# Reordered start-up: TensorE warm-up transposes, a later turn of the vector rows, and query constants and weight folds interleaved with the row transposes

A Trainium2 kernel in raw Bass, reviewed for correctness before it was run.

## The reference

~~~python
import numpy as np
import jax
import jax.numpy as jnp
def _softmax(x, axis=-1):
    return jax.nn.softmax(x, axis=axis)
def _gelu(x):
    return jax.nn.gelu(x, approximate=True)
def _silu(x):
    return jax.nn.silu(x)
def _sigmoid(x):
    return jax.nn.sigmoid(x)
def _layernorm(x, axis=-1, eps=1e-05):
    m = jnp.mean(x, axis=axis, keepdims=True)
    v = jnp.var(x, axis=axis, keepdims=True)
    return (x - m) / jnp.sqrt(v + eps)
def _scatter_add(tgt, idx, src, axis=0):
    return tgt.at[idx].add(src)
def _segment_sum(src, seg, n):
    return jax.ops.segment_sum(src, seg, n)
kernel_name = 'mk_perceiver_d1_seqx_r2_9a9650'
def setup_inputs(seed: int=0):
    np.random.seed(seed)
    _w = jnp.asarray
    def _rec_inputs():
        import jax
        import jax.numpy as jnp
        _rk = jax.random.key(seed)
        x = -0.0003929 + 0.9999 * jax.random.normal(jax.random.fold_in(_rk, 1), (16, 64, 512), jnp.float32)
        _lenS = 64 - jax.random.randint(jax.random.fold_in(_rk, 7), (16,), 0, max(1, 64 // 4) + 1, jnp.int32)
        _lenS2 = 1601 - jax.random.randint(jax.random.fold_in(_rk, 8), (16,), 0, max(1, 1601 // 4) + 1, jnp.int32)
        _ctx_768P = jax.random.normal(jax.random.fold_in(_rk, 11), (16, 16, 384), jnp.float32)
        _ctx_768c = jax.random.dirichlet(jax.random.fold_in(_rk, 511), 0.3 * jnp.ones((16,), jnp.float32), (16, 1601))
        _ctx_768t = jnp.einsum('bsk,bkd->bsd', _ctx_768c, _ctx_768P)
        _ctx_768t = _ctx_768t * jax.lax.rsqrt(jnp.mean(jnp.square(_ctx_768t)) + 1e-12) * 0.953939
        ctx_768 = -7.36909e-05 + 0.999899 * (_ctx_768t + 0.3 * jax.random.normal(jax.random.fold_in(_rk, 611), (16, 1601, 384), jnp.float32))
        return (x, ctx_768)
    x, ctx_768 = _rec_inputs()
    def _L0_xattn_setup():
        import jax, jax.numpy as jnp
        import numpy as np
        EPS = 1e-05
        def layernorm(x, g, b):
            mu = jnp.mean(x, axis=-1, keepdims=True)
            var = jnp.mean(jnp.square(x - mu), axis=-1, keepdims=True)
            return (x - mu) * jax.lax.rsqrt(var + EPS) * g + b
        key = jax.random.key(seed)
        ks = jax.random.split(key, 12)
        B, L1, L2 = (8, 1024, 1024)
        D1, D2, E = (512, 384, 512)
        s1, s2, se = (D1 ** (-0.5), D2 ** (-0.5), E ** (-0.5))
        return {'modality1': jax.random.normal(ks[0], (B, L1, D1), jnp.float32), 'modality2': jax.random.normal(ks[1], (B, L2, D2), jnp.float32), 'ln1_g': jnp.ones((D1,), jnp.float32), 'ln1_b': jnp.zeros((D1,), jnp.float32), 'ln2_g': jnp.ones((D2,), jnp.float32), 'ln2_b': jnp.zeros((D2,), jnp.float32), 'Wq': jax.random.normal(ks[2], (D1, E), jnp.float32) * s1, 'bq': jax.random.normal(ks[3], (E,), jnp.float32) * 0.01, 'Wk': jax.random.normal(ks[4], (D2, E), jnp.float32) * s2, 'bk': jax.random.normal(ks[5], (E,), jnp.float32) * 0.01, 'Wv': jax.random.normal(ks[6], (D2, E), jnp.float32) * s2, 'bv': jax.random.normal(ks[7], (E,), jnp.float32) * 0.01, 'Wo': jax.random.normal(ks[8], (E, D1), jnp.float32) * se, 'bo': jax.random.normal(ks[9], (D1,), jnp.float32) * 0.01}
    _L0_xattn_all = _L0_xattn_setup()
    _L0_xattn_in = {k: v for k, v in _L0_xattn_all.items() if k in ('ln1_g', 'ln1_b', 'ln2_g', 'ln2_b', 'Wq', 'bq', 'Wk', 'bk', 'Wv', 'bv', 'Wo', 'bo')}
    del _L0_xattn_all
    def _L0_attn_setup():
        import jax, jax.numpy as jnp
        import numpy as np
        import math
        B, L, HID, H = (4, 512, 512, 16)
        DH = HID // H
        MAX_SEQ = 512
        key = jax.random.key(seed)
        ks = jax.random.split(key, 6)
        s = 0.02
        return {'x': jax.random.normal(ks[0], (B, L, HID), jnp.float32), 'Wq': jax.random.normal(ks[1], (HID, HID), jnp.float32) * s, 'bq': jnp.zeros((HID,), jnp.float32), 'Wk': jax.random.normal(ks[2], (HID, HID), jnp.float32) * s, 'bk': jnp.zeros((HID,), jnp.float32), 'Wv': jax.random.normal(ks[3], (HID, HID), jnp.float32) * s, 'bv': jnp.zeros((HID,), jnp.float32), 'Wo': jax.random.normal(ks[4], (HID, HID), jnp.float32) * s, 'bo': jnp.zeros((HID,), jnp.float32), 'rel_emb': jax.random.normal(ks[5], (2 * MAX_SEQ - 1, DH), jnp.float32) * s}
    _L0_attn_all = _L0_attn_setup()
    _L0_attn_in = {k: v for k, v in _L0_attn_all.items() if k in ('Wq', 'bq', 'Wk', 'bk', 'Wv', 'bv', 'Wo', 'bo', 'rel_emb')}
    del _L0_attn_all
    def _L0_ffn_setup():
        import jax, jax.numpy as jnp
        import numpy as np
        EMB = 512
        FF = 4 * EMB
        def _ternary(w):
            scale = jnp.maximum(jnp.mean(jnp.abs(w)), 1e-08)
            w_t = jnp.clip(jnp.round(w / scale), -1.0, 1.0)
            return w + jax.lax.stop_gradient(w_t - w)
        key = jax.random.key(seed)
        kx, k1, k2, kb1, kb2 = jax.random.split(key, 5)
        x = jax.random.normal(kx, (4, 1024, EMB), dtype=jnp.float32)
        lim1 = 1.0 / np.sqrt(EMB)
        lim2 = 1.0 / np.sqrt(FF)
        W1 = jax.random.uniform(k1, (FF, EMB), jnp.float32, -lim1, lim1)
        b1 = jax.random.uniform(kb1, (FF,), jnp.float32, -lim1, lim1)
        W2 = jax.random.uniform(k2, (EMB, FF), jnp.float32, -lim2, lim2)
        b2 = jax.random.uniform(kb2, (EMB,), jnp.float32, -lim2, lim2)
        return {'x': x, 'W1': W1, 'b1': b1, 'W2': W2, 'b2': b2}
    _L0_ffn_all = _L0_ffn_setup()
    _L0_ffn_in = {k: v for k, v in _L0_ffn_all.items() if k in ('W1', 'b1', 'W2', 'b2')}
    del _L0_ffn_all
    return {'x': x, 'ctx_768': ctx_768, 'L0_xattn_ln1_g': _L0_xattn_in['ln1_g'], 'L0_xattn_ln1_b': _L0_xattn_in['ln1_b'], 'L0_xattn_ln2_g': _L0_xattn_in['ln2_g'], 'L0_xattn_ln2_b': _L0_xattn_in['ln2_b'], 'L0_xattn_Wq': _L0_xattn_in['Wq'], 'L0_xattn_bq': _L0_xattn_in['bq'], 'L0_xattn_Wk': _L0_xattn_in['Wk'], 'L0_xattn_bk': _L0_xattn_in['bk'], 'L0_xattn_Wv': _L0_xattn_in['Wv'], 'L0_xattn_bv': _L0_xattn_in['bv'], 'L0_xattn_Wo': _L0_xattn_in['Wo'], 'L0_xattn_bo': _L0_xattn_in['bo'], 'L0_attn_Wq': _L0_attn_in['Wq'], 'L0_attn_bq': _L0_attn_in['bq'], 'L0_attn_Wk': _L0_attn_in['Wk'], 'L0_attn_bk': _L0_attn_in['bk'], 'L0_attn_Wv': _L0_attn_in['Wv'], 'L0_attn_bv': _L0_attn_in['bv'], 'L0_attn_Wo': _L0_attn_in['Wo'], 'L0_attn_bo': _L0_attn_in['bo'], 'L0_attn_rel_emb': _L0_attn_in['rel_emb'], 'L0_ffn_W1': _L0_ffn_in['W1'], 'L0_ffn_b1': _L0_ffn_in['b1'], 'L0_ffn_W2': _L0_ffn_in['W2'], 'L0_ffn_b2': _L0_ffn_in['b2']}
def reference(x, ctx_768, L0_xattn_ln1_g, L0_xattn_ln1_b, L0_xattn_ln2_g, L0_xattn_ln2_b, L0_xattn_Wq, L0_xattn_bq, L0_xattn_Wk, L0_xattn_bk, L0_xattn_Wv, L0_xattn_bv, L0_xattn_Wo, L0_xattn_bo, L0_attn_Wq, L0_attn_bq, L0_attn_Wk, L0_attn_bk, L0_attn_Wv, L0_attn_bv, L0_attn_Wo, L0_attn_bo, L0_attn_rel_emb, L0_ffn_W1, L0_ffn_b1, L0_ffn_W2, L0_ffn_b2):
    import jax
    import jax.numpy as jnp
    def _L0_xattn_ref(modality1, modality2, ln1_g, ln1_b, ln2_g, ln2_b, Wq, bq, Wk, bk, Wv, bv, Wo, bo):
        import jax, jax.numpy as jnp
        import numpy as np
        EPS = 1e-05
        def layernorm(x, g, b):
            mu = jnp.mean(x, axis=-1, keepdims=True)
            var = jnp.mean(jnp.square(x - mu), axis=-1, keepdims=True)
            return (x - mu) * jax.lax.rsqrt(var + EPS) * g + b
        E = Wq.shape[1]
        scaling = E ** (-0.5)
        x1 = layernorm(modality1, ln1_g, ln1_b)
        x2 = layernorm(modality2, ln2_g, ln2_b)
        q = x1 @ Wq + bq
        k = x2 @ Wk + bk
        v = x2 @ Wv + bv
        scores = jnp.einsum('bqe,bke->bqk', q, k) * scaling
        attn = jax.nn.softmax(scores, axis=-1)
        ctx = jnp.einsum('bqk,bke->bqe', attn, v)
        return ctx @ Wo + bo
    def _L0_attn_ref(x, Wq, bq, Wk, bk, Wv, bv, Wo, bo, rel_emb):
        import jax, jax.numpy as jnp
        import numpy as np
        import math
        B, L, HID, H = (4, 512, 512, 16)
        DH = HID // H
        MAX_SEQ = 512
        b, l, hid = x.shape
        dh = rel_emb.shape[1]
        h = hid // dh
        max_seq = (rel_emb.shape[0] + 1) // 2
        def heads(y):
            return y.reshape(b, l, h, dh).transpose(0, 2, 1, 3)
        q = heads(x @ Wq + bq)
        k = heads(x @ Wk + bk)
        v = heads(x @ Wv + bv)
        scores = jnp.einsum('bhid,bhjd->bhij', q, k) / math.sqrt(dh)
        scores = jnp.clip(scores, -100000.0, 100000.0)
        pos_idx = jnp.arange(l)[:, None] - jnp.arange(l)[None, :] + max_seq - 1
        rel_pos = rel_emb[pos_idx]
        scores = scores + jnp.einsum('bhid,ijd->bhij', q, rel_pos)
        attn = jax.nn.softmax(scores, axis=-1)
        attn = attn / (attn.sum(axis=-1, keepdims=True) + 1e-08)
        ctx = jnp.einsum('bhij,bhjd->bhid', attn, v)
        ctx = ctx.transpose(0, 2, 1, 3).reshape(b, l, hid)
        return ctx @ Wo + bo
    def _L0_ffn_ref(x, W1, b1, W2, b2):
        import jax, jax.numpy as jnp
        import numpy as np
        EMB = 512
        FF = 4 * EMB
        def _ternary(w):
            scale = jnp.maximum(jnp.mean(jnp.abs(w)), 1e-08)
            w_t = jnp.clip(jnp.round(w / scale), -1.0, 1.0)
            return w + jax.lax.stop_gradient(w_t - w)
        h = jnp.einsum('bsd,fd->bsf', x, _ternary(W1)) + b1
        h = jax.nn.gelu(h, approximate=False)
        out = jnp.einsum('bsf,df->bsd', h, _ternary(W2)) + b2
        return out
    x = x + _L0_xattn_ref(_layernorm(x, axis=-1), ctx_768, L0_xattn_ln1_g, L0_xattn_ln1_b, L0_xattn_ln2_g, L0_xattn_ln2_b, L0_xattn_Wq, L0_xattn_bq, L0_xattn_Wk, L0_xattn_bk, L0_xattn_Wv, L0_xattn_bv, L0_xattn_Wo, L0_xattn_bo)
    x = x + _L0_attn_ref(_layernorm(x, axis=-1), L0_attn_Wq, L0_attn_bq, L0_attn_Wk, L0_attn_bk, L0_attn_Wv, L0_attn_bv, L0_attn_Wo, L0_attn_bo, L0_attn_rel_emb)
    x = x + _L0_ffn_ref(_layernorm(x, axis=-1), L0_ffn_W1, L0_ffn_b1, L0_ffn_W2, L0_ffn_b2)
    return x
_drawn_inputs = setup_inputs
def setup_inputs(seed=0):
    import zlib
    import numpy as np
    out = dict(_drawn_inputs(seed))
    spreads = {'L0_xattn_ln1_g': (1.0, 0.2),
     'L0_xattn_ln1_b': (0.0, 0.621),
     'L0_xattn_ln2_g': (1.0, 0.2),
     'L0_xattn_ln2_b': (0.0, 0.1),
     'L0_attn_bq': (0.0, 0.8),
     'L0_attn_bk': (0.0, 2.0),
     'L0_attn_bv': (0.0, 0.1),
     'L0_attn_bo': (0.0, 0.1)}
    factors = {'L0_xattn_bq': 37.261,
     'L0_xattn_bk': 64.0,
     'L0_xattn_bv': 7.594,
     'L0_xattn_bo': 7.241,
     'L0_attn_Wq': 8.0,
     'L0_attn_Wk': 8.0,
     'L0_attn_rel_emb': 8.0,
     'L0_ffn_b1': 50.597,
     'L0_ffn_b2': 64.0}
    for name, (base, spread) in spreads.items():
        noise = np.random.default_rng([zlib.crc32(name.encode()), seed]).standard_normal(out[name].shape)
        drawn = base * np.exp(spread * noise) if base else spread * noise
        out[name] = jnp.asarray(drawn.astype(out[name].dtype))
    for name, factor in factors.items():
        out[name] = (out[name] * factor).astype(out[name].dtype)
    return out
~~~

## The kernel before

This version passed the check below.

Parts that the change does not touch are left out, as marked.

~~~python
from contextlib import ExitStack
import concourse.bass as bass
from concourse import mybir
F32 = mybir.dt.float32
F16 = mybir.dt.float16
BF16 = mybir.dt.bfloat16
ALU = mybir.AluOpType
ACT = mybir.ActivationFunctionType
AX = mybir.AxisListType
P = 128
def build_program(nc, A, out):
    B, L, D = A["x"].shape
    _, S, DC = A["ctx_768"].shape
    E = A["L0_xattn_Wq"].shape[1]
    ROWS = B * L
    NT = ROWS // P
    KD, KC, KE = D // P, DC // P, E // P
    FT = S // P
    TAIL = S - FT * P
    NJ = FT + 1
    NP = B // 2
    CH = 4
    NCH = (NJ + CH - 1) // CH
    NL = (NJ + 1) // 2
    LEAD = 5
    NK = FT * P + TAIL
    SCALE = float(E) ** -0.5
    EPS = 1e-5
    ctx = ExitStack()
    with ctx:
        def sb(name, shape, dt=F32):
            return ctx.enter_context(nc.sbuf_tensor(name, shape, dt))
        def sem(name):
            return ctx.enter_context(nc.semaphore(name))
        bank = [ctx.enter_context(nc.psum_tensor(f"bank{i}", [P, 512], F32)) for i in range(2)]
        s_ps = ctx.enter_context(nc.psum_tensor("s_ps", [P, 2048], F32))
        scores_ps = [s_ps[:, 0:1024], s_ps[:, 1024:2048]]
        u_ps = ctx.enter_context(nc.psum_tensor("u_ps", [P, 512], F32))
        max_ps = ctx.enter_context(nc.psum_tensor("max_ps", [P, 512], F32))
        ones_f = sb("ones_f", [P, P])
        ident_f = sb("ident_f", [P, P])
        ident_h = sb("ident_h", [P, P], F16)
        minus_half = sb("minus_half", [P, 16])
        x_sb = sb("x_sb", [P, NT, D])
        VEC = {}
        rows = 0
        for key, n in (("xattn_ln1_g", KD), ("xattn_ln1_b", KD), ("xattn_bq", KE), ("xattn_bk", KE),
                       ("xattn_ln2_g", KC), ("xattn_ln2_b", KC), ("xattn_bv", KE), ("attn_bq", KD),
                       ("attn_bk", KD), ("ffn_b1", A["L0_ffn_b1"].shape[0] // P)):
            VEC[key] = (rows, n)
            rows += n
        NVEC = rows
        vec = sb("vec", [P, NVEC])
        vec_s = sb("vec_s", [P, NVEC])
        def cols(key, c):
            return vec_s[:, VEC[key][0] + c:VEC[key][0] + c + 1]
        def col(key, c):
            return vec[:, VEC[key][0] + c:VEC[key][0] + c + 1]
        yT_all = sb("yT_all", [P, KD, ROWS])
        cT = yT_all[:, 0:KC, :]
        t_vec = sb("t_vec", [P, KE])
        u_const = sb("u_const", [P, KC])
        c_const = sb("c_const", [P, 1])
        cq = sb("cq", [P, NT])
        sv_vec = sb("sv_vec", [P, KE])
        AREA = 174 * 1024 - 64
        area = sb("area", [P, AREA // 4])
        def carve(at, shape, dt=F32):
# ... lines 69 to 74 left out
            v = v if dt == F32 else v.bitcast(dt)
            if len(shape) > 2:
                letters = "abcde"[:len(shape) - 1]
                v = v.rearrange(f"p ({' '.join(letters)}) -> p {' '.join(letters)}", **{l: n for l, n in zip(letters[1:], shape[2:])})
            return v, at + (size + 3) // 4 * 4
# ... lines 80 to 82 left out
        wqT, at = carve(at, [P, KE, D])
        wkT, at = carve(at, [P, KE, DC + 1])
        wqk, at = carve(at, [P, KD, DC + 1])
        xwo, _ = carve(0, [P, KE, D])
        xwv, _ = carve(KD * E * 4, [P, KC, E])
        wvT, _ = carve((KD + KC) * E * 4, [P, KE, DC])
        DENSE_KEPT = at
        vec_rows, _ = carve(at, [NVEC, P])
        xwvo, at = carve(at, [P, KC, D])
        ln_st, ln_at = carve(at, [P, NT, 6])
# ... lines 93 to 97 left out
        F = A["L0_ffn_b1"].shape[0]
        KF = F // P
        H = D // A["L0_attn_rel_emb"].shape[1]
        DH = D // H
        HC = P // DH
        HP = H // 2
        REL = 2 * L
        MAXP = (A["L0_attn_rel_emb"].shape[0] + 1) // 2
# ... lines 106 to 112 left out
        DENSE_BIG = at
        WPIECE = 4 * F // 4
# ... lines 115 to 120 left out
        a_sb, at = carve(at, [P, KC, ROWS])
        raw = pair([P, 2, NJ, DC])
        y, _ = carve(at - 2 * NJ * DC * 4, [P, NT, D])
        xT = pair([P, 2, KC, CH * P])
        yw, _ = carve(at - 2 * KC * CH * P * 4, [P, D])
        pb, at = carve(at, [P, NK])
        NS = 2 * NJ
# ... lines 128 to 140 left out
        NSLOT = ROWS // P
# ... lines 142 to 145 left out
        awo, at = carve(at, [P, KD, D])
        cnat, at = carve(at, [P, DC])
        assert at <= DENSE_KEPT
        at = DENSE_BIG
# ... lines 150 to 184 left out
        WSUM, WSCALE, WTHR, WNTHR, BMAX, FS, FINV, BEXP = 56, 28, 30, 32, 39, 40, 41, 42
        ksc = sm(48, KD)
        skew = nc.dram_tensor("skew", (P, H * REL), F32, kind="Internal").ap()
        ws, wr, ww = bank[0], bank[1], max_ps
        hbank = [s_ps[:, 512 * i:512 * (i + 1)] for i in range(HC)]
        gbank = [scores_ps[1][:, 0:512], scores_ps[1][:, 512:1024]]
        names = []
        names += ("consts_ready ident_ready padding_set vec_loaded vec_turned vec_ready wq_loaded "
                    "wk_loaded xvo_loaded").split()
        names += ("ln_stat ln_aggr ln_var ln_rstd ln_done xT_ready yT_out").split()
        names += ("query_weights_ps query_weights_out crow_ps cq_products cq_sums cq_ready folded_ps a_ready xvo_ps "
                    "xvo_taken").split()
        names += ("key_stats_done key_moments_done negmu_ready var_ready rstd_ready key_normed key_normed_v key_turned "
# ... lines 198 to 219 left out
        OUT_S = 3 * KE
        OUT_T = OUT_S + KE
        OUT_C = OUT_T + KD + 2
        XVO_TURNED, XVO_ROW = KE, KE + KC + 1
        WO_OUT = KE
        EXTRA = {j: ("fold", j) for j in range(KC)}
        EXTRA |= {KC + i: ("xvo", i) for i in range(XVO_ROW + 1)}
        PT_USES = [(k, q, g) for k in range(NP + 2) for q, g in ((k - 1, 0), (k - 2, NCH), (k - 1, 1), (k - 1, 2), (k - 1, 3))
                   if 0 <= q < NP]
        PT_COUNT = {(q, g): i for i, (k, q, g) in enumerate(PT_USES)}
        FBANK = [wr, ww, wr, ww]
        TURN_AT = [{"k": [0], "relative": [1, 2], "values": [3]},
                   {"scores": [4], "xattn_o": [5], "y_turn": [6], "q": [7], "k": [8], "relative": [9], "att_turn": [10, 11],
                    "values": [12], "att_values": [13], "att_o": [14, 15]}]
        W_BUF = [0, 1, 2, 3, 0, 1, 0, 1]
        W_BEFORE = {4: 0, 5: 1, 6: 4, 7: 5}
        NW = 8
# ... lines 237 to 245 left out
        POOL_NORMS = 2 * (NJ - NCH + 1)
# ... lines 247 to 265 left out
        def _(sp):
            sp.dma_start(wk[:, :, :], A["L0_xattn_Wk"].rearrange("(c p) e -> p c e", p=P)).then_inc(s["wk_loaded"], 16)
            sp.dma_start(wq[:, :, :], A["L0_xattn_Wq"].rearrange("(c p) e -> p c e", p=P)).then_inc(s["wq_loaded"], 16)
            for key, (r, n) in VEC.items():
                sp.dma_start(vec_rows[r:r + n, :], A["L0_" + key].rearrange("(c p) -> c p", p=P)).then_inc(s["vec_loaded"], 16)
            for t in range(NT):
                sp.dma_start(x_sb[:, t, :], A["x"].rearrange("b l d -> (b l) d")[t * P:(t + 1) * P, :]).then_inc(x_loaded[t // (NT // 2)], 16)
# ... lines 273 to 283 left out
            for k in range(NL):
                load_pair(0, k)
            sp.wait_ge(s["query_weights_ps"], 2 * KE + KD + 4)
            sp.dma_start(xwv, A["L0_xattn_Wv"].rearrange("(c p) e -> p c e", p=P)).then_inc(s["xvo_loaded"], 16)
            sp.dma_start(xwo, A["L0_xattn_Wo"].rearrange("(c p) e -> p c e", p=P)).then_inc(s["xvo_loaded"], 16)
# ... lines 289 to 312 left out
            for dst, key in ((awq, "attn_Wq"), (awk, "attn_Wk"), (awv, "attn_Wv"), (awo, "attn_Wo")):
                sp.dma_start(dst, A["L0_" + key].rearrange("(c p) e -> p c e", p=P)).then_inc(s["dense_loaded"], 16)
            sp.wait_ge(s["pt_taken"], len(PT_USES))
            def load_w(i):
                if i in W_BEFORE:
# ... lines 318 to 353 left out
        def _(pool):
            pool.memset(ones_f[:, :], 1.0).then_inc(s["consts_ready"], 1)
            pool.memset(minus_half[:, :], -0.5).then_inc(s["consts_ready"], 1)
            pool.wait_ge(s["consts_ready"], 2)
            pool.affine_select(out=ident_f[:, :], in_=ones_f[:, :], compare_op=ALU.is_equal, fill=0.0, base=0,
                               pattern=[[-1, P]], channel_multiplier=1).then_inc(s["ident_ready"], 1)
            for i in range(4):
# ... lines 361 to 381 left out
            def pw(a, b, t, var, done):
                pool.wait_ge(s[var], t + 1)
                pool.tensor_tensor(sm(b), sm(a), minus_half[:, 0:1], ALU.pow).then_inc(s[done], 1)
            pool.wait_ge(s["pt_taken"], len(PT_USES))
            pool.affine_select(out=anti_f[:, :], in_=ones_f[:, :], compare_op=ALU.is_equal, fill=0.0, base=-(P - 1),
                               pattern=[[1, P]], channel_multiplier=1).then_inc(s["anti_ready"], 1)
            pool.wait_ge(s["anti_ready"], 1)
            pool.wait_ge(s["rows_loaded"], 16 * (HC + 3))
            pool.tensor_tensor(xbo, xbo, xvo_bias, ALU.add).then_inc(s["x_biased"], 1)
            pool.wait_ge(s["x_biased"], 1)
            def with_bias(ts):
                for t in ts:
                    pool.tensor_tensor(x_sb[:, t, :], x_sb[:, t, :], xbo, ALU.add).then_inc(s["x_biased"], 1)
            with_bias([0])
            def dense(t, proj, att, ffn):
                if proj:
                    pw(VE1, RS1, t, "ln1_var", "ln1_rstd")
                if isinstance(t, int) and t == 0:
                    with_bias(range(1, NT))
                if att:
                    pw(VE2, RS2, t - 1, "ln2_var", "ln2_rstd")
                    pool.wait_ge(s["att_out_taken"], t)
                    at_least(pool, s["out_ready"], t - 1)
                    pool.tensor_tensor(xb2, zc, fb2, ALU.add).then_inc(s["residual2_ready"], 1)
            run_dense(pool, dense)
        @block.scalar
        def _(act):
            act.wait_ge(s["ident_ready"], 1)
            act.copy(ident_h[:, :], ident_f[:, :]).then_inc(s["ident_ready"], 1)
            act.wait_ge(s["vec_ready"], 2)
            for e in range(KE):
                act.wait_ge(s["query_weights_ps"], e + 1)
                act.copy(wkT[:, e, 0:DC], tb[e][:, 0:DC]).then_inc(s["query_weights_out"], 1)
            for e in range(KE):
                act.wait_ge(s["query_weights_ps"], KE + e + 1)
                act.copy(wqT[:, e, :], tb[e]).then_inc(s["query_weights_out"], 1)
            act.wait_ge(s["query_weights_ps"], 2 * KE + 2)
            for e in range(KE):
                act.activation(wkT[:, e, DC:DC + 1], u_ps[:, e:e + 1], ACT.Identity, bias=col("xattn_bk", e), scale=1.0).then_inc(s["query_weights_out"], 1)
            act.wait_ge(s["query_weights_ps"], 2 * KE + 2)
            for e in range(KE):
                act.activation(t_vec[:, e:e + 1], u_ps[:, KE + e:KE + e + 1], ACT.Identity, bias=col("xattn_bq", e), scale=1.0).then_inc(s["query_weights_out"], 1)
            for c in range(KD):
                act.wait_ge(s["query_weights_ps"], 2 * KE + 3 + c)
                act.activation(wqk[:, c, :], tb[c][:, 0:DC + 1], ACT.Identity, bias=0.0, scale=col("xattn_ln1_g", c)).then_inc(s["query_weights_out"], 1)
            act.wait_ge(s["query_weights_ps"], 2 * KE + KD + 4)
            act.copy(u_const[:, :], u_ps[:, 8:8 + KC]).then_inc(s["query_weights_out"], 1)
            act.copy(c_const[:, :], u_ps[:, 16:17]).then_inc(s["query_weights_out"], 1)
            def rows_out(h):
                for t in range(NT // 2 * h, NT // 2 * (h + 1)):
                    act.wait_ge(s["xT_ready"], t + 1)
                    act.copy(yT_all[:, :, t * P:(t + 1) * P], xb3[t % 3][:, :].rearrange("p (c r) -> p c r", c=KD)).then_inc(s["yT_out"], 1)
            def xvo_out(i, src):
                act.wait_ge(s["xvo_ps"], i + 1)
                if i == 0:
                    for e in range(KE):
                        act.activation(sv_vec[:, e:e + 1], src[:, e:e + 1], ACT.Identity, bias=col("xattn_bv", e), scale=1.0).then_inc(s["xvo_taken"], 1)
                elif i <= XVO_TURNED:
                    act.copy(wvT[:, i - 1, :], src[:, 0:DC]).then_inc(s["xvo_taken"], 1)
                elif i < XVO_ROW:
                    m = i - XVO_TURNED - 1
                    act.activation(xwvo[:, m, :], src[:, :], ACT.Identity, bias=0.0, scale=col("xattn_ln2_g", m)).then_inc(s["xvo_taken"], 1)
                else:
                    act.copy(xvo_bias, src[:, :]).then_inc(s["xvo_taken"], 1)
            rows_out(0)
            rows_out(1)
            def magnitude(i, half):
                if half == 0:
                    act.wait_ge(wsum_loaded[i % 4], 16 * (i // 4 + 1))
                part = wsum_raw[:, i % 4, half * WPIECE // 2:(half + 1) * WPIECE // 2]
                act.activation(part, part, ACT.Abs, bias=0.0, scale=1.0, accum_out=sm(WSUM + 2 * i + half)).then_inc(s["wsum_done"], 1)
            def evacuate(p, j):
                c, m = NCH * p + j // CH, P if j < FT else TAIL
                if c == 1:
                    act.wait_ge(s["cq_sums"], NT)
                at_least(act, s["chunk_scored"], c - 1)
                for u in range(2):
                    act.wait_ge(s["key_turned"], 2 * (NJ * p + j) + u + 1)
                    act.copy(xT[c % 2][:, u, :, (j % CH) * P:(j % CH) * P + m],
                             bank[u][:, 0:KC * P].rearrange("p (c k) -> p c k", c=KC)[:, :, 0:m]).then_inc(s["turned_copied"], 1)
            def exps(q, part):
                sl = slice(0, CH * P) if part == 0 else slice(CH * P, NK)
                act.wait_ge(s["exp_bias_ready"], q + 1)
                act.activation(pb[:, sl], s_ps[:, sl], ACT.Exp, bias=ebias[:, :], scale=1.0,
                               accum_out=zs[:, part:part + 1]).then_inc(s["exp_done"], 1)
            def pt_out(q, g):
                n = min(CH, NJ - CH * g)
                act.wait_ge(s["pt_turned"], PT_COUNT[q, g] + 1)
                before = NJ * q + CH * g - NSLOT + n if g >= 2 else NJ * (q - 1) + (FT if g == 0 else NJ)
                at_least(act, s["tile_weighted"], before)
                o = CH * g % NSLOT
                m = P if n == CH else TAIL
                act.copy(pT[0:m, o:o + n, :], max_ps[0:m, 0:n * P].rearrange("p (s k) -> p s k", k=P)).then_inc(s["pt_taken"], 1)
            def context_out(r):
                act.wait_ge(s["pt_turned"], PT_COUNT[r, NCH] + 1)
                act.copy(cT[:, :, r * P:(r + 1) * P], max_ps[:, 0:KC * P].rearrange("p (c q) -> p c q", c=KC)).then_inc(s["pt_taken"], 1)
            for p in range(NP + 2):
                q, r = p - 1, p - 2
                for j in range(NJ):
                    if p < NP:
                        evacuate(p, j)
                        if p == 0 and j in EXTRA and EXTRA[j][0] == "xvo":
                            xvo_out(EXTRA[j][1], (u_ps, max_ps)[j % 2])
                        if 2 <= p < 6 and j in (3, 5, 8, 11):
                            n = (3, 5, 8, 11).index(j)
# ... lines 487 to 504 left out
            def pt_out(t):
                for i in range(2):
                    act.wait_ge(s["probs_turned"], 2 * t + i + 1)
                    at_least(act, s["values_ps"], t)
                    act.copy(ptT[:, 4 * i:4 * i + 4, :].rearrange("p a b -> p (a b)"), gbank[i]).then_inc(s["probs_taken"], 1)
            def yT_out(t):
                act.wait_ge(s["y_turned"], t + 1)
                at_least(act, s["v_ps"], t)
                act.copy(yT.rearrange("p a b -> p (a b)"), ws[:, :]).then_inc(s["yT_taken"], 1)
            def q_out(t):
                act.wait_ge(s["q_ps"], t + 1)
# ... lines 516 to 524 left out
            def g_out(t):
                act.wait_ge(s["relative_ps"], t + 1)
                at_least(act, s["skew_stored"], 16 * t)
                for h in (2, 3, 0, 1):
                    act.copy(gs[:, KD * h:KD * (h + 1), :].rearrange("p a b -> p (a b)"), hbank[h]).then_inc(s["relative_taken"], 1)
            def z_out(t):
                act.wait_ge(s["z_turned"], t + 1)
                at_least(act, s["hidden_ps"], 4 * t)
                act.copy(zh.rearrange("p a b -> p (a b)"), ww[:, :]).then_inc(s["z_high_ready"], 1)
            def turned_out(t, place):
                if not isinstance(t, int) or t > 1:
                    return
                for g in TURN_AT[t].get(place, []):
                    act.wait_ge(s["turned_w_ps"], g + 1)
                    i, half = g // 2, g % 2
                    src = u_ps[:, :].bitcast(F16)
                    if i < NW // 2:
                        act.copy(w1T[:, 2 * half:2 * half + 2, 4 * i * P:4 * (i + 1) * P], src.rearrange("p (o f) -> p o f", o=2)).then_inc(s["turned_w_taken"], 1)
                    else:
                        act.copy(w2T[:, 8 * half:8 * half + 8, (i - 4) * P:(i - 3) * P], src.rearrange("p (f o) -> p f o", f=8)).then_inc(s["turned_w_taken"], 1)
            def dense(t, proj, att, ffn):
                turned_out(t, "scores")
                turned_out(t, "xattn_o")
                if ffn:
                    z_out(t - 2)
                    gelus(t - 2, range(3))
                if proj:
                    yT_out(t)
                turned_out(t, "y_turn")
                if ffn:
                    gelus(t - 2, [3])
                if att:
                    row_exp(t - 1)
                if proj:
                    q_out(t)
                    turned_out(t, "q")
                    k_out(t)
                    turned_out(t, "k")
                    g_out(t)
                turned_out(t, "relative")
                if att:
                    pt_out(t - 1)
                for place in ("att_turn", "values", "att_values", "att_o"):
                    turned_out(t, place)
            run_dense(act, dense)
        @block.tensor
        def _(pe):
            pe.wait_ge(s["ident_ready"], 2)
            pe.wait_ge(s["vec_loaded"], 16 * len(VEC))
            pe.transpose(max_ps[:, 0:NVEC], vec_rows[:, :], ident_f[0:NVEC, 0:NVEC]).then_inc(s["vec_turned"], 1)
            pe.wait_ge(s["wk_loaded"], 16)
            for e in range(KE):
                for c in range(KC):
                    ins = pe.transpose(tb[e][:, c * P:(c + 1) * P], wk[:, c, e * P:(e + 1) * P], ident_f[:, :])
                ins.then_inc(s["query_weights_ps"], 1)
            pe.wait_ge(s["wq_loaded"], 16)
            for e in range(KE):
                pe.wait_ge(s["query_weights_out"], e + 1)
                for c in range(KD):
                    ins = pe.transpose(tb[e][:, c * P:(c + 1) * P], wq[:, c, e * P:(e + 1) * P], ident_f[:, :])
                ins.then_inc(s["query_weights_ps"], 1)
            pe.wait_ge(s["vec_ready"], 2)
            for n, (w, vec_key, kk) in enumerate(((wk, "xattn_ln2_b", KC), (wq, "xattn_ln1_b", KD))):
                for e in range(KE):
                    for c in range(kk):
                        ins = pe.matmul(u_ps[:, KE * n + e:KE * n + e + 1], w[:, c, e * P:(e + 1) * P], col(vec_key, c),
                                        start=(c == 0), stop=(c == kk - 1))
                ins.then_inc(s["query_weights_ps"], 1)
            pe.wait_ge(s["query_weights_out"], OUT_S)
            for c in range(KD):
                for e in range(KE):
                    ins = pe.matmul(tb[c][:, 0:DC + 1], wqT[:, e, c * P:(c + 1) * P], wkT[:, e, :], start=(e == 0), stop=(e == KE - 1))
                ins.then_inc(s["query_weights_ps"], 1)
            pe.wait_ge(s["query_weights_out"], OUT_T)
            for m in range(KC):
                for e in range(KE):
                    ins = pe.matmul(u_ps[:, 8 + m:9 + m], wkT[:, e, m * P:(m + 1) * P], t_vec[:, e:e + 1], start=(e == 0), stop=(e == KE - 1))
            ins.then_inc(s["query_weights_ps"], 1)
            for e in range(KE):
                ins = pe.matmul(u_ps[:, 16:17], t_vec[:, e:e + 1].to_broadcast([P, P]), wkT[:, e, DC:DC + 1], start=(e == 0), stop=(e == KE - 1))
            ins.then_inc(s["query_weights_ps"], 1)
            def turn_rows(h):
                for t in range(NT // 2 * h, NT // 2 * (h + 1)):
                    pe.wait_ge(s["ln_done"], NT + t + 1)
                    at_least(pe, s["yT_out"], t - 2)
                    for c in range(KD):
                        ins = pe.transpose(xb3[t % 3][:, c * P:(c + 1) * P], y[:, t, c * P:(c + 1) * P], ident_f[:, :])
                    ins.then_inc(s["xT_ready"], 1)
            def const_row():
                pe.wait_ge(s["query_weights_out"], OUT_T + KD)
                for c in range(KD):
                    ins = pe.matmul(tb[3][:, c * P:(c + 1) * P], wqk[:, c, DC:DC + 1].to_broadcast([P, P]), ident_f[:, :], start=True, stop=True)
                ins.then_inc(s["crow_ps"], 1)
            def fold(h, m, dst):
                if m == 0:
                    pe.wait_ge(s["yT_out"], NT // 2 * (h + 1))
                    pe.wait_ge(s["query_weights_out"], OUT_C)
                for c in range(KD):
                    ins = pe.matmul(dst[:, :], wqk[:, c, m * P:(m + 1) * P], yT_all[:, c, h * 512:(h + 1) * 512], start=(c == 0), stop=(c == KD - 1))
                ins.then_inc(s["folded_ps"], 1)
            def xvo(i, dst):
                if i == 0:
                    pe.wait_ge(s["xvo_loaded"], 32)
                    for e in range(KE):
                        for c in range(KC):
                            ins = pe.matmul(dst[:, e:e + 1], xwv[:, c, e * P:(e + 1) * P], col("xattn_ln2_b", c), start=(c == 0), stop=(c == KC - 1))
                elif i <= XVO_TURNED:
                    for c in range(KC):
                        ins = pe.transpose(dst[:, c * P:(c + 1) * P], xwv[:, c, (i - 1) * P:i * P], ident_f[:, :])
                elif i < XVO_ROW:
                    m = i - XVO_TURNED - 1
                    pe.wait_ge(s["xvo_taken"], WO_OUT + XVO_TURNED)
                    for e in range(KE):
                        ins = pe.matmul(dst[:, :], wvT[:, e, m * P:(m + 1) * P], xwo[:, e, :], start=(e == 0), stop=(e == KE - 1))
                else:
                    for e in range(KE):
                        ins = pe.matmul(dst[:, :], sv_vec[:, e:e + 1].to_broadcast([P, P]), xwo[:, e, :], start=(e == 0), stop=(e == KE - 1))
                ins.then_inc(s["xvo_ps"], 1)
            def extra(j):
                kind, i = EXTRA[j]
                dst = (u_ps, max_ps)[j % 2]
                if kind == "fold":
                    if i >= 2:
                        pe.wait_ge(s["a_ready"], KC + i - 1)
                    fold(1, i, dst)
                else:
                    if i < 2:
                        pe.wait_ge(s["a_ready"], KC + i + 2)
                    else:
                        pe.wait_ge(s["xvo_taken"], WO_OUT + i - 2)
                    xvo(i, dst)
            const_row()
            turn_rows(0)
            for m in range(KC):
                fold(0, m, tb[m])
            turn_rows(1)
            def turn(p, j):
                b, m = p % 2, P if j < FT else TAIL
                if j % CH < CH - 1:
                    pe.wait_ge(s["key_normed"], POOL_NORMS * p + 2 * (j - j // CH) + 2)
                else:
                    pe.wait_ge(s["key_normed_v"], 2 * (NCH - 1) * p + 2 * (j // CH) + 2)
                if p == 0 and j == 0:
                    pe.wait_ge(s["yT_out"], NT)
                for u in range(2):
                    at_least(pe, s["turned_copied"], 2 * (NJ * p + j) + u - 1)
                    for c in range(KC):
                        ins = pe.transpose(bank[u][:, c * P:c * P + m], raw[b][0:m, u, j, c * P:(c + 1) * P], ident_f[0:m, 0:m])
                    ins.then_inc(s["key_turned"], 1)
            def scores(p, ch):
                x = xT[(NCH * p + ch) % 2]
                n = min(CH, NJ - CH * ch) * P if ch < NCH - 1 else TAIL
                if ch == 0 and p in (0, NP // 2):
                    pe.wait_ge(s["a_ready"], KC * (1 + p // (NP // 2)))
                if p == 0 and ch == NCH - 1:
                    pe.wait_ge(s["cq_sums"], NT)
                at_least(pe, s["exp_done"], 2 * p - 1 if ch == 0 else 2 * p)
                pe.wait_ge(s["turned_copied"], 2 * (NJ * p + min(CH * (ch + 1), NJ)))
                for c in range(KC):
                    for u in range(2):
                        ins = pe.matmul(s_ps[u * L:(u + 1) * L, ch * CH * P:ch * CH * P + n], a_sb[:, c, (2 * p + u) * L:(2 * p + u + 1) * L],
                                        x[:, u, c, 0:n], start=(c == 0), stop=(c == KC - 1))
                ins.then_inc(s["chunk_scored"], 1)
            def turn_probs(q, g):
# ... lines 689 to 694 left out
                for i in range(n):
                    ins = pe.transpose(max_ps[0:m, i * P:(i + 1) * P], pb[:, (CH * g + i) * P:(CH * g + i) * P + m], ident_f[:, :])
                ins.then_inc(s["pt_turned"], 1)
            def weighted(q, j):
# ... lines 699 to 703 left out
                for u in range(2):
                    ins = pe.matmul(u_ps[u * L:(u + 1) * L, 0:DC], pT[0:m, j % NSLOT, u * L:(u + 1) * L], raw[b][0:m, u, j, :],
                                    start=(j == 0), stop=(j == NJ - 1))
                ins.then_inc(s["tile_weighted"], 1)
            def turn_context(r):
                pe.wait_ge(s["pt_taken"], PT_COUNT[r, NCH])
                pe.wait_ge(s["context_scaled"], r + 1)
                for c in range(KC):
                    ins = pe.transpose(max_ps[:, c * P:(c + 1) * P], cnat[:, c * P:(c + 1) * P], ident_f[:, :])
                ins.then_inc(s["pt_turned"], 1)
            for p in range(NP + 2):
                q, r = p - 1, p - 2
                for j in range(NJ):
# ... lines 717 to 739 left out
                    if p < NP and j == NJ - 1:
                        scores(p, 2)
                        scores(p, 3)
            pe.wait_ge(s["pt_taken"], len(PT_USES))
            pe.wait_ge(s["dense_loaded"], 16 * 4)
            def small_sums():
# ... lines 746 to 750 left out
                pe.wait_ge(s["b1_step"], 1)
                pe.transpose(gbank[0][0:1, 0:P], sm(BMAX), ident_f[:, :]).then_inc(s["small_ps"], 1)
                pe.wait_ge(s["b1_step"], 2)
                pe.matmul(gbank[1][:, 0:2], ones_f[0:1, :], small[0:1, 44:46], start=True, stop=True).then_inc(s["small_ps"], 1)
            def turn_w(t, place):
                if not isinstance(t, int) or t > 1:
                    return
                for g in TURN_AT[t].get(place, []):
# ... lines 759 to 761 left out
                    for b in range(8):
                        at = (b % 4) * D + (2 * half + b // 4) * P if i < NW // 2 else (8 * half + b) * P
                        ins = pe.transpose(u_ps[:, b * P // 2:(b + 1) * P // 2].bitcast(F16), wter[i % 3][:, at:at + P], ident_h[:, :])
                    ins.then_inc(s["turned_w_ps"], 1)
            def xattn_o(t):
# ... lines 767 to 794 left out
            def att_turn(t):
                pe.wait_ge(s["probs_ready"], t + 1)
                for i in range(2):
                    for q in range(4):
                        hp = 4 * i + q
                        ins = pe.transpose(gbank[i][:, q * P:(q + 1) * P], psb[:, 2 * hp:2 * hp + 2, :].rearrange("p a b -> p (a b)"), ident_f[:, :])
                    ins.then_inc(s["probs_turned"], 1)
            def y_turn(t):
                pe.wait_ge(s["y_ready"], t + 1)
                for c in range(KD):
                    ins = pe.transpose(ws[:, c * P:(c + 1) * P], yn[:, c * P:(c + 1) * P], ident_f[:, :])
                ins.then_inc(s["y_turned"], 1)
            def ffn_out(t, quarters):
# ... lines 808 to 811 left out
                for f in range(KF // 4 * quarters[0], KF // 4 * (quarters[-1] + 1)):
                    for g in (gh, gl):
                        ins = pe.matmul(u_ps[:, :], g[:, f, :], w2T[:, f, :], start=(f == 0 and g is gh), stop=(f == KF - 1 and g is gl))
                if quarters[-1] == 3:
                    ins.then_inc(s["ffn_out_ps"], 1)
# ... lines 817 to 919 left out
        def _(dve):
            def stats(w):
# ... lines 922 to 933 left out
                if j % CH == CH - 1 or j == NJ - 1:
# ... lines 935 to 938 left out
                    dve.tensor_scalar(negmu[b][:, sl], mv[b][:, sl, 0], -1.0, None, ALU.mult).then_inc(s["negmu_ready"], 1)
            dve.wait_ge(s["vec_turned"], 1)
            dve.tensor_copy(vec[:, :], max_ps[:, 0:NVEC]).then_inc(s["vec_ready"], 1)
            dve.tensor_scalar(vec_s[:, :], max_ps[:, 0:NVEC], SCALE, None, ALU.mult).then_inc(s["vec_ready"], 1)
            for u in range(2):
                dve.memset(mv[u][:, :, :], 1.0).then_inc(s["padding_set"], 1)
# ... lines 945 to 974 left out
            def weights(h, c, src):
                dve.wait_ge(s["folded_ps"], KC * h + c + 1)
                dve.tensor_scalar(a_sb[:, c, h * 512:(h + 1) * 512], src[:, :], u_const[:, c:c + 1], cols("xattn_ln2_g", c), ALU.add,
                                  ALU.mult).then_inc(s["a_ready"], 1)
            def query_constants():
                dve.wait_ge(s["crow_ps"], 1)
                dve.wait_ge(s["ln_done"], 2 * NT)
                for t in range(NT):
                    at_least(dve, s["cq_sums"], t)
                    dve.tensor_tensor_reduce(yw, y[:, t, :], tb[3][:, :], 1.0, 0.0, ALU.mult, ALU.add, cq[:, t:t + 1]).then_inc(s["cq_sums"], 1)
                dve.wait_ge(s["cq_sums"], NT)
                dve.wait_ge(s["query_weights_out"], OUT_C)
                dve.tensor_scalar(cq[:, :], cq[:, :], c_const[:, :], SCALE, ALU.add, ALU.mult).then_inc(s["cq_ready"], 1)
            query_constants()
            for c in range(KC):
# ... lines 990 to 1015 left out
            def context(r):
                dve.wait_ge(s["tile_weighted"], NJ * (r + 1))
                dve.wait_ge(s["reciprocal_ready"], r + 1)
                at_least(dve, s["pt_turned"], PT_COUNT[r - 1, NCH] + 1 if r >= 1 else 0)
                dve.tensor_scalar(cnat, u_ps[:, 0:DC], rz[:, r % 2:r % 2 + 1], None, ALU.mult).then_inc(s["context_scaled"], 1)
            for p in range(NP + 2):
                q, r = p - 1, p - 2
# ... lines 1023 to 1045 left out
            def small_values():
# ... lines 1047 to 1049 left out
                dve.wait_ge(s["b1_max_step"], 2)
                dve.tensor_scalar(ksc[:, :], vec[:, VEC["attn_bk"][0]:VEC["attn_bk"][0] + KD], DH ** -0.5, None, ALU.mult).then_inc(s["b1_step"], 1)
                for w in range(2):
                    link(dve.tensor_reduce(sm(WSCALE + w), ww[:, NW * w:NW * (w + 1)], AX.X, ALU.add))
# ... lines 1054 to 1058 left out
                INT = mybir.dt.int32
# ... lines 1060 to 1064 left out
            def ternary(i):
# ... lines 1066 to 1071 left out
                dve.scalar_tensor_tensor(out=wter[i % 3], in0=wraw[W_BUF[i]], scalar=sm(WTHR + i // 4), in1=wneg, op0=ALU.is_gt,
                                         op1=ALU.subtract).then_inc(s["ternary_done"], 1)
            dve.wait_ge(s["pt_taken"], len(PT_USES))
            dve.tensor_reduce(sm(BMAX), vec[:, VEC["ffn_b1"][0]:VEC["ffn_b1"][0] + KF], AX.X, ALU.max, apply_absolute_value=True).then_inc(s["b1_step"], 1)
            def context_tile(t):
                at_least(dve, s["xattn_ps"], t)
# ... lines 1078 to 1088 left out
            def softmax_a(t):
# ... lines 1090 to 1097 left out
                dve.wait_ge(s["rowmax_done"], t + 1)
                dve.tensor_tensor(ssb, ssb, rows16[:, 0, :].unsqueeze(2).to_broadcast([P, H, L]), ALU.subtract).then_inc(s["rowsub_done"], 1)
            def softmax_b(t):
                dve.wait_ge(s["rowexp_done"], t + 1)
# ... lines 1102 to 1110 left out
                lk(dve.tensor_tensor(rows16[:, 4, :], rows16[:, 4, :], rows16[:, 2, :], ALU.mult), 5)
                dve.tensor_tensor(psb, psb, rows16[:, 4, :].unsqueeze(2).to_broadcast([P, H, L]), ALU.mult).then_inc(s["probs_ready"], 1)
            def x1(t):
                dve.wait_ge(s["x_biased"], t + 2)
# ... lines 1115 to 1146 left out
            def result(t):
                dve.wait_ge(s["ffn_out_ps"], t + 1)
                dve.wait_ge(s["residual2_ready"], t + 1)
                at_least(dve, s["stored"], 16 * t)
                dve.scalar_tensor_tensor(out=ot, in0=u_ps[:, :], scalar=sm(FINV), in1=xb2, op0=ALU.mult, op1=ALU.add).then_inc(s["out_ready"], 1)
            def dense(t, proj, att, ffn):
                first = t if isinstance(t, int) and t < 2 else None
# ... lines 1154 to 1191 left out
def kernel(**inputs):
# ... lines 1193 to 1198 left out
    for name, a in inputs.items():
        a = _np.ascontiguousarray(a)
        arrays[f"in_{name}_dram"] = a
        args[name] = nc.dram_tensor(f"in_{name}_dram", a.shape, _mybir.dt.from_np(a.dtype), kind="ExternalInput").ap()
    out = nc.dram_tensor("out_dram", inputs["x"].shape, _mybir.dt.float32, kind="ExternalOutput").ap()
# ... lines 1204 to 1206 left out
~~~

## The change

The change shortens the start of the kernel. TensorE runs 20 throwaway identity transposes while the weights are still loading, so that its clock is released before real work arrives. The turn of the small vectors moves behind the Wk and Wq transposes so that it no longer holds them up. The query-constant matmuls, their evacuation and the last first-half fold are interleaved with the row transposes, so that TensorE and ScalarE wait for each other less.

~~~diff
--- before.py
+++ after.py
@@ -23,8 +23,9 @@
     NCH = (NJ + CH - 1) // CH
     NL = (NJ + 1) // 2
     LEAD = 5
     NK = FT * P + TAIL
+    WARM = 20
     SCALE = float(E) ** -0.5
     EPS = 1e-5
     ctx = ExitStack()
     with ctx:
@@ -407,15 +408,15 @@
         @block.scalar
         def _(act):
             act.wait_ge(s["ident_ready"], 1)
             act.copy(ident_h[:, :], ident_f[:, :]).then_inc(s["ident_ready"], 1)
-            act.wait_ge(s["vec_ready"], 2)
             for e in range(KE):
                 act.wait_ge(s["query_weights_ps"], e + 1)
                 act.copy(wkT[:, e, 0:DC], tb[e][:, 0:DC]).then_inc(s["query_weights_out"], 1)
             for e in range(KE):
                 act.wait_ge(s["query_weights_ps"], KE + e + 1)
                 act.copy(wqT[:, e, :], tb[e]).then_inc(s["query_weights_out"], 1)
+            act.wait_ge(s["vec_ready"], 2)
             act.wait_ge(s["query_weights_ps"], 2 * KE + 2)
             for e in range(KE):
                 act.activation(wkT[:, e, DC:DC + 1], u_ps[:, e:e + 1], ACT.Identity, bias=col("xattn_bk", e), scale=1.0).then_inc(s["query_weights_out"], 1)
             act.wait_ge(s["query_weights_ps"], 2 * KE + 2)
@@ -423,11 +424,8 @@
                 act.activation(t_vec[:, e:e + 1], u_ps[:, KE + e:KE + e + 1], ACT.Identity, bias=col("xattn_bq", e), scale=1.0).then_inc(s["query_weights_out"], 1)
             for c in range(KD):
                 act.wait_ge(s["query_weights_ps"], 2 * KE + 3 + c)
                 act.activation(wqk[:, c, :], tb[c][:, 0:DC + 1], ACT.Identity, bias=0.0, scale=col("xattn_ln1_g", c)).then_inc(s["query_weights_out"], 1)
-            act.wait_ge(s["query_weights_ps"], 2 * KE + KD + 4)
-            act.copy(u_const[:, :], u_ps[:, 8:8 + KC]).then_inc(s["query_weights_out"], 1)
-            act.copy(c_const[:, :], u_ps[:, 16:17]).then_inc(s["query_weights_out"], 1)
             def rows_out(h):
                 for t in range(NT // 2 * h, NT // 2 * (h + 1)):
                     act.wait_ge(s["xT_ready"], t + 1)
                     act.copy(yT_all[:, :, t * P:(t + 1) * P], xb3[t % 3][:, :].rearrange("p (c r) -> p c r", c=KD)).then_inc(s["yT_out"], 1)
@@ -443,8 +441,11 @@
                     act.activation(xwvo[:, m, :], src[:, :], ACT.Identity, bias=0.0, scale=col("xattn_ln2_g", m)).then_inc(s["xvo_taken"], 1)
                 else:
                     act.copy(xvo_bias, src[:, :]).then_inc(s["xvo_taken"], 1)
             rows_out(0)
+            act.wait_ge(s["query_weights_ps"], 2 * KE + KD + 4)
+            act.copy(u_const[:, :], u_ps[:, 8:8 + KC]).then_inc(s["query_weights_out"], 1)
+            act.copy(c_const[:, :], u_ps[:, 16:17]).then_inc(s["query_weights_out"], 1)
             rows_out(1)
             def magnitude(i, half):
                 if half == 0:
                     act.wait_ge(wsum_loaded[i % 4], 16 * (i // 4 + 1))
@@ -569,10 +570,10 @@
             run_dense(act, dense)
         @block.tensor
         def _(pe):
             pe.wait_ge(s["ident_ready"], 2)
-            pe.wait_ge(s["vec_loaded"], 16 * len(VEC))
-            pe.transpose(max_ps[:, 0:NVEC], vec_rows[:, :], ident_f[0:NVEC, 0:NVEC]).then_inc(s["vec_turned"], 1)
+            for i in range(WARM):
+                pe.transpose(u_ps[:, i % 4 * P:(i % 4 + 1) * P], ident_f[:, :], ident_f[:, :])
             pe.wait_ge(s["wk_loaded"], 16)
             for e in range(KE):
                 for c in range(KC):
                     ins = pe.transpose(tb[e][:, c * P:(c + 1) * P], wk[:, c, e * P:(e + 1) * P], ident_f[:, :])
@@ -582,8 +583,10 @@
                 pe.wait_ge(s["query_weights_out"], e + 1)
                 for c in range(KD):
                     ins = pe.transpose(tb[e][:, c * P:(c + 1) * P], wq[:, c, e * P:(e + 1) * P], ident_f[:, :])
                 ins.then_inc(s["query_weights_ps"], 1)
+            pe.wait_ge(s["vec_loaded"], 16 * len(VEC))
+            pe.transpose(max_ps[:, 0:NVEC], vec_rows[:, :], ident_f[0:NVEC, 0:NVEC]).then_inc(s["vec_turned"], 1)
             pe.wait_ge(s["vec_ready"], 2)
             for n, (w, vec_key, kk) in enumerate(((wk, "xattn_ln2_b", KC), (wq, "xattn_ln1_b", KD))):
                 for e in range(KE):
                     for c in range(kk):
@@ -594,23 +597,24 @@
             for c in range(KD):
                 for e in range(KE):
                     ins = pe.matmul(tb[c][:, 0:DC + 1], wqT[:, e, c * P:(c + 1) * P], wkT[:, e, :], start=(e == 0), stop=(e == KE - 1))
                 ins.then_inc(s["query_weights_ps"], 1)
-            pe.wait_ge(s["query_weights_out"], OUT_T)
-            for m in range(KC):
-                for e in range(KE):
-                    ins = pe.matmul(u_ps[:, 8 + m:9 + m], wkT[:, e, m * P:(m + 1) * P], t_vec[:, e:e + 1], start=(e == 0), stop=(e == KE - 1))
-            ins.then_inc(s["query_weights_ps"], 1)
-            for e in range(KE):
-                ins = pe.matmul(u_ps[:, 16:17], t_vec[:, e:e + 1].to_broadcast([P, P]), wkT[:, e, DC:DC + 1], start=(e == 0), stop=(e == KE - 1))
-            ins.then_inc(s["query_weights_ps"], 1)
             def turn_rows(h):
                 for t in range(NT // 2 * h, NT // 2 * (h + 1)):
                     pe.wait_ge(s["ln_done"], NT + t + 1)
                     at_least(pe, s["yT_out"], t - 2)
                     for c in range(KD):
                         ins = pe.transpose(xb3[t % 3][:, c * P:(c + 1) * P], y[:, t, c * P:(c + 1) * P], ident_f[:, :])
                     ins.then_inc(s["xT_ready"], 1)
+            def query_constants():
+                pe.wait_ge(s["query_weights_out"], OUT_T)
+                for m in range(KC):
+                    for e in range(KE):
+                        ins = pe.matmul(u_ps[:, 8 + m:9 + m], wkT[:, e, m * P:(m + 1) * P], t_vec[:, e:e + 1], start=(e == 0), stop=(e == KE - 1))
+                ins.then_inc(s["query_weights_ps"], 1)
+                for e in range(KE):
+                    ins = pe.matmul(u_ps[:, 16:17], t_vec[:, e:e + 1].to_broadcast([P, P]), wkT[:, e, DC:DC + 1], start=(e == 0), stop=(e == KE - 1))
+                ins.then_inc(s["query_weights_ps"], 1)
             def const_row():
                 pe.wait_ge(s["query_weights_out"], OUT_T + KD)
                 for c in range(KD):
                     ins = pe.matmul(tb[3][:, c * P:(c + 1) * P], wqk[:, c, DC:DC + 1].to_broadcast([P, P]), ident_f[:, :], start=True, stop=True)
@@ -652,13 +656,15 @@
                         pe.wait_ge(s["a_ready"], KC + i + 2)
                     else:
                         pe.wait_ge(s["xvo_taken"], WO_OUT + i - 2)
                     xvo(i, dst)
+            turn_rows(0)
+            query_constants()
             const_row()
-            turn_rows(0)
-            for m in range(KC):
-                fold(0, m, tb[m])
+            fold(0, 0, tb[0])
+            fold(0, 1, tb[1])
             turn_rows(1)
+            fold(0, 2, tb[2])
             def turn(p, j):
                 b, m = p % 2, P if j < FT else TAIL
                 if j % CH < CH - 1:
                     pe.wait_ge(s["key_normed"], POOL_NORMS * p + 2 * (j - j // CH) + 2)
~~~

## The check

The check is the build for the chip, then a run in the instruction-level simulator with its race detector on. The run must end, and the outputs must be finite and agree with the reference within bounds. The ways it can end:

A. it passes
B. a data race: two accesses to the same memory (SBUF, PSUM or DRAM) that nothing orders, a PSUM bank conflict among them
C. a semaphore race: a wait that different increments can meet, or an increment or clear that is not ordered with a wait and can change what the wait sees
D. deadlock or hang: instructions wait on each other for ever, whether the build finds the cycle, the simulator stops, or the run times out
E. NaN or inf turns up in an output or on the way
F. wrong values: finite, but they differ from the reference by more than the check allows
G. a read of memory that was never written or still holds another tile's data, or an access out of bounds
H. the build refuses the kernel: no space, an operand or instruction that the hardware rules do not allow, or a check of the builder such as low-precision accumulation
I. the chip stops the program with an error

## The review, before the run

Constants: NT=8, KD=4, KC=3, KE=4, so `OUT_S`=12, `OUT_T`=16, `OUT_C`=22. `query_weights_ps` reaches 4+4+2+4+2=16.

**Deadlock at the moved vector turn.** DVE begins with `dve.wait_ge(s["vec_turned"], 1)`, and TensorE now raises that only after the Wq transposes. Those need `query_weights_out` up to KE from ScalarE. An ACT wait on `vec_ready` left at the top would close a cycle, but it moved below the wkT and wqT copies. Those copies need only `query_weights_ps` 1 to 8: 1 to 4 depend on DMA and identity alone, and 5 to 8 also on the wkT copies, which come first on ScalarE and need only 1 to 4. No cycle. `col(...)` is read on ACT and PE only after `vec_ready` ≥ 2.

**Deadlock at the moved constants.**
- After wqk (`query_weights_out`=20), ACT runs `rows_out(0)`, then waits for `query_weights_ps` ≥ 16.
- PE runs `turn_rows(0)`. Only t=3 needs ACT (`yT_out` ≥ 1), and ACT supplies it after `xT_ready`=1.
- PE then runs `query_constants` (waits 16) and `const_row` (waits 20). Both counts are reached before `rows_out(0)`.
- `fold(0, 0, …)` waits `yT_out` ≥ 4 and 22. ACT gives 22 after the two copies, before `rows_out(1)`.
- `turn_rows(1)` needs `yT_out` 2 to 5, and `rows_out(1)` proceeds in step.
- DVE's own `query_constants` waits for `ln_done` 16 and `crow_ps`. The row normalisation shows no dependence on the folds.
- SP's wait for 16 comes after the weight, vector, x and pair-0 loads, so nothing that PE needs is queued behind it.

**u_ps.** The warm-up writes all four 128-column slices with no semaphore. No other engine touches the bank until ACT waits for `query_weights_ps` ≥ 10. Repeated writes are PE against PE, and the Trainium skill's PSUM page says matmuls complete in program order. The later column groups start with `start=(c == 0)`, so leftover written-bits do no harm. The constants in columns 8–10 and 16 are written after `OUT_T`, when ACT has finished with columns 0–7. The next writer, `fold(1, 0, u_ps)`, waits for `OUT_C`, so ACT's two delayed reads are finished.

**max_ps.** The vector turn writes it and DVE reads it twice; PE waits for `vec_ready` ≥ 2 before going on. If `xb3[2]` is max_ps, the t=2 write is ordered by that wait.

**tb and xb3.** Their definitions are hidden. The wait on `cq_sums` before score chunk 3 shows that tb[3] is the last bank of s_ps. xb3 cannot contain u_ps: the old code wrote t=0 to 2 with no order against ACT's `u_const` read, and it passed. It cannot overlap tb either: the old `turn_rows(1)` followed the folds without waiting for `a_ready`. tb[0..3] are free of ACT readers at count 20. Moving `fold(0, 2, tb[2])` behind `turn_rows(1)` keeps the order of `folded_ps` increments, so `weights(0, 2, …)` still matches the third.

**SBUF.**
- `vec_rows` lies under `xwvo`, which ACT writes only after `xvo_ps`, long after the turn.
- The early wkT and wqT copies lie below `DENSE_KEPT`, so they cannot touch `vec_rows`.
- xwv and xwo reload the wk and wq region after count 16, when all reads of wk and wq are finished.
- wvT covers part of wqT, which is last read by the wqk matmuls.
- `u_const` reaches DVE through `folded_ps` (behind 22); `c_const` has its own wait for `OUT_C`.
- `t_vec` is read after `OUT_T`. The first-half folds read the yT_all columns of the first half while ACT writes the second half.

**Semaphores.** `query_weights_ps` is raised only by PE and `query_weights_out` only by ACT. Their order is unchanged, so every threshold keeps its meaning.

**Build and numerics.** `i % 4 * P` parses as `(i % 4) * P`, so slices stay within 512. The two functions named `query_constants` live in separate scopes. The arithmetic is the same; `ident_f` is written before `ident_ready` ≥ 2.

Least trusted: the unsignalled warm-up writes into u_ps, and the hidden makeup of `xb3`.

A 93%, B 3%, C 0.5%, D 2%, E 0.3%, F 0.5%, G 0.3%, H 0.3%, I 0.1%.

Forecast: A.

## The result

The version passed the check. It also gave the right result on a Trainium2 chip.

## An earlier try

An earlier version of this change deadlocked:

~~~text
DeadlockException: Deadlock detected!
simulate(): machine quiescent with 53 timeline(s) still parked — deadlock:
  core 0 I-2041: parked on DeviceAcquire { device: Engine { engine: PE, component: WAIT_STAGE }, role: OTHER, parts: DeviceParts { mask: 65535, mode: 0 } }
  core 0 I-2041: parked on SemWait { wait: SyncWait { sync_type: semaphore, id: 115, ant_name: Some("yT_out"), wait_mode: sem_ge_imm, wait_value: Some(1), wait_reg: None }, receive_overhead_ns: 29 }
  core 0 I-2042: parked on DeviceAcquire { device: Engine { engine: PE, component: WAIT_STAGE }, role: OTHER, parts: DeviceParts { mask: 65535, mode: 0 } }
  core 0 I-2043: parked on DeviceAcquire { device: Engine { engine: PE, component: WAIT_STAGE }, role: OTHER, parts: DeviceParts { mask: 65535, mode: 0 } }
  core 0 I-2044: parked on DeviceAcquire { device: Engine { engine: PE, component: WAIT_STAGE }, role: OTHER, parts: DeviceParts { mask: 65535, mode: 0 } }
  core 0 I-2046: parked on DeviceAcquire { device: Engine { engine: PE, component: WAIT_STAGE }, role: OTHER, parts: DeviceParts { mask: 65535, mode: 0 } }
[cut]
~~~

From that version to this one:

~~~diff
--- before.py
+++ after.py
@@ -419,38 +419,38 @@
             act.wait_ge(s["query_weights_ps"], 2 * KE + 2)
             for e in range(KE):
                 act.activation(wkT[:, e, DC:DC + 1], u_ps[:, e:e + 1], ACT.Identity, bias=col("xattn_bk", e), scale=1.0).then_inc(s["query_weights_out"], 1)
             act.wait_ge(s["query_weights_ps"], 2 * KE + 2)
             for e in range(KE):
                 act.activation(t_vec[:, e:e + 1], u_ps[:, KE + e:KE + e + 1], ACT.Identity, bias=col("xattn_bq", e), scale=1.0).then_inc(s["query_weights_out"], 1)
             for c in range(KD):
                 act.wait_ge(s["query_weights_ps"], 2 * KE + 3 + c)
                 act.activation(wqk[:, c, :], tb[c][:, 0:DC + 1], ACT.Identity, bias=0.0, scale=col("xattn_ln1_g", c)).then_inc(s["query_weights_out"], 1)
-            act.wait_ge(s["query_weights_ps"], 2 * KE + KD + 4)
-            act.copy(u_const[:, :], u_ps[:, 8:8 + KC]).then_inc(s["query_weights_out"], 1)
-            act.copy(c_const[:, :], u_ps[:, 16:17]).then_inc(s["query_weights_out"], 1)
             def rows_out(h):
                 for t in range(NT // 2 * h, NT // 2 * (h + 1)):
                     act.wait_ge(s["xT_ready"], t + 1)
                     act.copy(yT_all[:, :, t * P:(t + 1) * P], xb3[t % 3][:, :].rearrange("p (c r) -> p c r", c=KD)).then_inc(s["yT_out"], 1)
             def xvo_out(i, src):
                 act.wait_ge(s["xvo_ps"], i + 1)
                 if i == 0:
                     for e in range(KE):
                         act.activation(sv_vec[:, e:e + 1], src[:, e:e + 1], ACT.Identity, bias=col("xattn_bv", e), scale=1.0).then_inc(s["xvo_taken"], 1)
                 elif i <= XVO_TURNED:
                     act.copy(wvT[:, i - 1, :], src[:, 0:DC]).then_inc(s["xvo_taken"], 1)
                 elif i < XVO_ROW:
                     m = i - XVO_TURNED - 1
                     act.activation(xwvo[:, m, :], src[:, :], ACT.Identity, bias=0.0, scale=col("xattn_ln2_g", m)).then_inc(s["xvo_taken"], 1)
                 else:
                     act.copy(xvo_bias, src[:, :]).then_inc(s["xvo_taken"], 1)
             rows_out(0)
+            act.wait_ge(s["query_weights_ps"], 2 * KE + KD + 4)
+            act.copy(u_const[:, :], u_ps[:, 8:8 + KC]).then_inc(s["query_weights_out"], 1)
+            act.copy(c_const[:, :], u_ps[:, 16:17]).then_inc(s["query_weights_out"], 1)
             rows_out(1)
             def magnitude(i, half):
                 if half == 0:
                     act.wait_ge(wsum_loaded[i % 4], 16 * (i // 4 + 1))
                 part = wsum_raw[:, i % 4, half * WPIECE // 2:(half + 1) * WPIECE // 2]
                 act.activation(part, part, ACT.Abs, bias=0.0, scale=1.0, accum_out=sm(WSUM + 2 * i + half)).then_inc(s["wsum_done"], 1)
             def evacuate(p, j):
                 c, m = NCH * p + j // CH, P if j < FT else TAIL
                 if c == 1:
~~~

## Which parts matter

Each of these was run through the same check:

- the change without its part at lines 427 to 447 (from `act.wait_ge(s["query_weights_ps"], 2 * KE + KD + 4)`) of the kernel before: deadlocked ("DeadlockException: Deadlock detected! / simulate(): machine quiescent with 53 timeline(s) still parked — deadlock: /   core 0 I-2041: parked on DeviceAcquire { device: Engine { engine: PE, component: WAIT_STAGE }, role: OTHER, parts: DeviceParts { mask: 65535, mode: 0 } }")
- the change without its part at lines 586 to 605 (from `pe.wait_ge(s["vec_ready"], 2)`) of the kernel before: deadlocked ("DeadlockException: Deadlock detected! / simulate(): machine quiescent with 57 timeline(s) still parked — deadlock: /   core 0 I-1977: parked on DeviceAcquire { device: Engine { engine: PE, component: WAIT_STAGE }, role: OTHER, parts: DeviceParts { mask: 65535, mode: 0 } }")
- the change without its part at lines 613 to 661 (from `def const_row():`) of the kernel before: deadlocked ("DeadlockException: Deadlock detected! / simulate(): machine quiescent with 65 timeline(s) still parked — deadlock: /   core 0 I-2052: parked on DeviceAcquire { device: Engine { engine: PE, component: WAIT_STAGE }, role: OTHER, parts: DeviceParts { mask: 65535, mode: 0 } }")

## Why

**ScalarE's wait for the query constants.** This is the place that decides the outcome.
- TensorE code order: wqk matmuls (`query_weights_ps` = 14), `turn_rows(0)`, `query_constants()` (15 and 16), `const_row()`, `fold(0, 0, tb[0])`, `fold(0, 1, tb[1])`, `turn_rows(1)`, `fold(0, 2, tb[2])`.
- ScalarE code order: wqk copies (`query_weights_out` = 20), `rows_out(0)`, the wait for `2 * KE + KD + 4` = 16, the two constant copies (21 and 22), `rows_out(1)`.

In `turn_rows(0)`, `at_least(pe, s["yT_out"], t - 2)` first asks for a positive value at t=3, where it needs 1. ScalarE raises that in `rows_out(0)`, which now needs nothing from `query_constants()`. TensorE then reaches 16, ScalarE reaches 22, and the `OUT_C` wait in `fold(0, 0, …)` is met before `turn_rows(1)`.

The earlier try had ScalarE's wait for 16 in front of `rows_out(0)`, while TensorE already had `turn_rows(0)` in front of `query_constants()`. TensorE waited at t=3 for `yT_out` ≥ 1, and ScalarE, not yet in `rows_out(0)`, waited for 16. ScalarE's side of this follows from the code; the printed report lines show TensorE's side: `yT_out` with `wait_value: Some(1)`, a value that among the printed waits only t=3 requests. The run without the part at lines 427 to 447 restores the same order and deadlocked too.

Moving the wait too far would also close a cycle. Behind `rows_out(1)`, ScalarE would wait at t=4 for `xT_ready` = 5 from `turn_rows(1)`, while TensorE, earlier in its code, waited in `fold(0, 0, …)` for 22 (not run).

**The vector turn.** TensorE turns Wk, then Wq, then the vector rows. ScalarE copies wkT and wqT, then waits for `vec_ready`. VectorE waits for `vec_turned` first. With ScalarE's `vec_ready` wait left at the top, TensorE's Wq turns would wait for `query_weights_out` = 1, ScalarE for VectorE, and VectorE for the turn behind those Wq turns (not run).

**The other two part-out runs.** They change which instructions are emitted as well as the order.
- Without lines 586 to 605, the vector turn is gone from its old place and not added in the new one. The old query-constant block also stays, behind TensorE's wait for `vec_ready`. No printed line then raises `vec_turned`, and `vec_ready` cannot follow.
- Without lines 613 to 661, the query constants are emitted nowhere. `query_weights_ps` stops at 14 and ScalarE's wait for 16 cannot be met.

The printed tool lines name no semaphore for these, so both accounts come from the code. They show that the removal half of a move needs the insertion half. They do not test other orders.

**u_ps.** The warm-up transposes and the later sums are all written by TensorE, and the Trainium skill's PSUM page says matmuls start and complete in program order. The start-up matmul groups that follow in this bank open with `start=(c == 0)` or `start=(e == 0)`, so nothing from the warm-up is added in. ScalarE first reads the bank at `query_weights_ps` ≥ 10. Its delayed reads of columns 8 to 10 and 16 end before `OUT_C`, which `fold(1, 0, …)` requires before writing the bank.

**SP.** Its wait for 16 now also depends on `turn_rows(0)`, and so on the x rows. The x loads stand earlier in SP's code. Behind that wait they would have closed another cycle (not run).

**Not settled.** The definitions of `tb` and `xb3` are left out of the listing, so their separation from u_ps and from each other rests on the passing runs and on inference. No run removes the warm-up alone, and no timing is shown.

## On a chip

The chip run gave the right result, but no timing is shown from either the simulator or the chip, so whether the start became faster stays open. The Trainium skill's TensorE page says transposes do not count as busy for the clock gate in the same way as matmuls, so it is open whether 20 transposes release the clock at all.

## The review in hindsight

The forecast was right. The deciding step was placing ScalarE's wait for 16 after `rows_out(0)` and then working out "Only t=3 needs ACT (`yT_out` ≥ 1), and ACT supplies it". That is exactly the wait at which the earlier try stopped. The review then carried the counts on to 20 and 22 and placed 22 before `rows_out(1)`, which rules out the cycle on the other side. It also caught that the `vec_ready` wait could not stay at the top of ScalarE's code.

Two small points remain. It named the warm-up writes and `xb3` as least trusted and put B above D. The failing versions that were run all deadlocked, and one of them differs by the place of one block of three lines. It also wrote that the wait on `cq_sums` "shows" tb[3] to be the last bank of s_ps. That wait only suggests it.

## What to carry to other kernels

When work is moved on one engine past a loop that hands buffers back and forth with a second engine, write out both engines' orders and find the first trip that needs the other engine; here that was t=3 of a three-buffer rotation. A wait on the second engine for the moved work must come after the part of its loop that lets the first engine reach that work. When a block is moved, check that it is still emitted exactly once, because a dropped increment that another engine waits for also ends in a deadlock.
